# A change to a kernel

A Trainium2 kernel in raw Bass. Each change is traced through the code before it is run; then its result is given, and at the end why.

## The inputs

The reference program's inputs, by name, type and shape:

~~~text
x: float32 [4, 512, 256]
ctx_1024: float32 [4, 512, 256]
g_xattn: float32 [1]
g_ffn: float32 [1]
L0_xattn_Wq: float32 [256, 256]
L0_xattn_bq: float32 [256]
L0_xattn_Wk: float32 [256, 256]
L0_xattn_bk: float32 [256]
L0_xattn_Wv: float32 [256, 256]
L0_xattn_bv: float32 [256]
L0_xattn_Wo: float32 [256, 256]
L0_xattn_bo: float32 [256]
L0_ffn_w_router: float32 [256, 8]
L0_ffn_fc1_w: float32 [8, 256, 512]
L0_ffn_fc2_w: float32 [8, 256, 256]
L0_ffn_gate_w: float32 [256, 512]
L0_ffn_up_w: float32 [256, 512]
L0_ffn_down_w: float32 [512, 256]
~~~

## The kernel

This version passes the check below. Parts that the changes do not touch are left out, as marked.

~~~python
from contextlib import ExitStack
import concourse.bass as bass
from concourse import mybir
P = 128
ALU = mybir.AluOpType
ACT = mybir.ActivationFunctionType
AX = mybir.AxisListType
F32 = mybir.dt.float32
BF16 = mybir.dt.bfloat16
U32 = mybir.dt.uint32
I32 = mybir.dt.int32
def flamingo_layer(nc, x, ctxT, g_xattn, g_ffn, WqT, bq, WkT, bk, WvT, bv, WoT, bo,
                   w_router, fc1_w, fc2_w, gate_w, up_w, down_w, out):
    B, S, D = x.shape
    H = 16
    DK = D // H
    T = B * S
    NT = T // P
    TB = S // P
    DC = D // P
# ... lines 21 to 23 left out
    ISH = gate_w.shape[1]
    IC = ISH // P
    G = 4
    NG = H // G
    GROUPS = B * NG
# ... lines 29 to 33 left out
    VW = 2 * DK
    VS = DK + 1
    VROW = (H - 1) * VS + VW
    UR = 32
# ... lines 38 to 56 left out
    with ExitStack() as stack:
# ... lines 58 to 64 left out
        before = sb("before", [P, P])
        ones = sb("ones", [P, P])
        W = {n: sb(f"w_{n}", [P, DC, D]) for n in "qkvo"}
        wr = sb("wr", [P, DC, 32])
        LT = sb("LT", [P, 2, P])
        wgate = sb("wgate", [P, DC, ISH])
        wup = sb("wup", [P, DC, ISH])
        wdown = sb("wdown", [P, IC, D])
# ... lines 73 to 80 left out
        tg = sb("tg", [P, 2])
        X = sb("X", [P, NT, D])
# ... lines 83 to 93 left out
        PS = stack.enter_context(nc.psum_tensor("PS", [P, 8, 512], F32))
        fc1 = R3[:, :].rearrange("p (c e n) -> p c e n", c=DC, e=E)
        XN = R2[:, 0:2048].rearrange("p (s t d) -> p s t d", s=2, t=TB)
        XNT = R2[:, 2048:4096].rearrange("p (s c n) -> p s c n", s=2, c=DC)
        CT = R2[:, 4096:6144].rearrange("p (s c n) -> p s c n", s=2, c=DC)
# ... lines 99 to 103 left out
        PT = R2[:, :].rearrange("p (k h n) -> p k h n", k=TB, h=G)
        VA = R4[:, 0:NT * VROW].rearrange("p (t w) -> p t w", t=NT)
        OT = [R4[:, NT * VROW + 512 * i:NT * VROW + 512 * (i + 1)] for i in range(2)]
# ... lines 107 to 110 left out
        H2T = R1[:, 0:4096].rearrange("p (c n) -> p c n", c=DC)
        SG = R2[:, 4096:5120].rearrange("p (s n) -> p s n", s=2)
        HS = R1[:, 4096:8192].rearrange("p (s c n) -> p s c n", s=2, c=IC)
        XG = R4[:, 3072:3072 + UN * DT].rearrange("p (s d) -> p s d", s=UN)
        XGT = R4[:, 768:1536].rearrange("p (s d) -> p s d", s=UN)
        HE = R4[:, 1536:2304].rearrange("p (s d) -> p s d", s=UN)
        HET = R4[:, 2304:3072].rearrange("p (s d) -> p s d", s=UN)
# ... lines 118 to 121 left out
        GA = R3[:, :].rearrange("p (t k d) -> p t k d", t=NT, k=2)
        LG = sb("LG", [P, NT, E])
        mx8 = sb("mx8", [P, NT, 8])
        ix8 = sb("ix8", [P, NT, 8], U32)
        ixf = sb("ixf", [P, NT, 2])
        io8 = sb("io8", [P, E])
        io16 = sb("io16", [P, NT])
# ... lines 129 to 133 left out
        OH = sb("OH", [P, NT, 2, E])
        OHS = sb("OHS", [P, NT, E])
        PRE = sb("PRE", [P, NT + 1, E])
        RK = sb("RK", [P, TB, E])
        PM = sb("PM", [P, NT, 2, E])
        posf = sb("posf", [P, NT, 2])
        pos = sb("pos", [P, NT, 2], U32)
# ... lines 141 to 143 left out
        cnt_gt = sb("cnt_gt", [P, E, NT])
# ... lines 145 to 161 left out
        sc = sb("sc", [P, 4, NT])
        scg = sb("scg", [P, 2, NT])
        w_in = {n: sem(f"w_in_{n}") for n in ("q", "k", "v", "o", "router", "shared", "fc1", "fc2", "bias", "small")}
# ... lines 165 to 184 left out
        st_done, exp_done, pv_done, ot_ready = sem("st_done"), sem("exp_done"), sem("pv_done"), sem("ot_ready")
        ot_t, rden_ready, ctx_ready = sem("ot_t"), sem("rden_ready"), sem("ctx_ready")
        ct_t, wo_done, x1_ready = (sem(n) for n in ("ct_t", "wo_done", "x1_ready"))
        ctt_ready, h2t_ready = sems("ctt_ready", DC), sems("h2t_ready", DC)
        wr_zero, lt_done, lt_ready = sem("wr_zero"), sem("lt_done"), sem("lt_ready")
        tg_bo_ready, x_biased = sem("tg_bo_ready"), sem("x_biased")
        h2_ready, h2_t, lg_done, lg_ready = (sem(n) for n in ("h2_ready", "h2_t", "lg_done", "lg_ready"))
# ... lines 192 to 195 left out
        gu_done, silu_ready, hs_ready, down_done, base_ready = (sem(n) for n in ("gu_done", "silu_ready", "hs_ready", "down_done", "base_ready"))
# ... lines 197 to 201 left out
        tile_ready, out_done = sem("tile_ready"), sem("out_done")
# ... lines 203 to 214 left out
        EARLY = 6 * G
        EARLY_V = ((0, 0, 0, 0), (0, 0, 0, 0), (0, 0, 0, 0), (1, 1, 1, 1))
        EARLY_J = ((0, 0, 0, 0), (0, 0, 0, 0), (2, 2, 2, 2), (2, 2, 3, 3))
        def smax_schedule(i, kt):
            s = 4 * i + 6 + kt
            return s if s < GROUPS * G else None
        OUT_AT = TB + 1
        M2_AT = 2 * TB + 2
        BE = B - 2
        COMBINED = ((0, 0, 0, 8), (2, 2, 2, 2))
        TAIL = TB * GROUPS - 6
        WARM = 16
        USERS = [("ctx_t", 0, 0), ("ctx_t", 0, 1), ("wo", 0, 0), ("wo", 0, 1), ("ctx_t", 1, 0), ("ctx_t", 1, 1),
# ... lines 228 to 235 stand in the diff
            if n >= IC * BE:
# ... lines 237 to 243 stand in the diff
            if n < 7:
                return (7, 6)[n % 2]
            if n < 12:
                return (7, 1)[n % 2]
            return (6, 4, 5)[n % 3] if n < EARLY else 3 + n % 3
        def max_user(n):
            users = [m for m in range(n) if smax_bank(m) == smax_bank(n)]
            return users[-1] + 1 if users else 0
        def v_bank(b, h):
            return ((0, 6), (6, 7), (6, 0), (6, 0))[b][h]
        def ctt(b, c):
            return CTT[:, b % 2, c, :]
        @block.sync
        def _(sp):
            sp.dma_start(CT[:, 0, :, :], ctxT[:, 0:S].rearrange("(c p) n -> p c n", p=P)).then_inc(ct_in[0], 16)
            sp.dma_start(W["k"][:, :, :], WkT.rearrange("(c p) n -> p c n", p=P)).then_inc(w_in["k"], 16)
            sp.dma_start(W["q"][:, :, :], WqT.rearrange("(c p) n -> p c n", p=P)).then_inc(w_in["q"], 16)
            sp.dma_start(CT[:, 1, :, :], ctxT[:, S:2 * S].rearrange("(c p) n -> p c n", p=P)).then_inc(ct_in[1], 16)
            for b in range(1, B):
                if b == 2:
                    sp.wait_ge(x_in[0], 16)
                sp.dma_start(X[:, b * TB:(b + 1) * TB, :], x[b].rearrange("(t p) d -> p t d", p=P)).then_inc(x_in[b], 16)
            sp.dma_start(bv_col[:, :], bv.rearrange("(c p) -> p c", p=P), allow_slow_non_contiguous=True)\
              .then_inc(w_in["small"], 16)
            for t_, src in ((gates[:, 0:1], g_xattn), (gates[:, 1:2], g_ffn), (bo_row[:, :], bo)):
                sp.dma_start(t_, src.partition_broadcast(P)).then_inc(w_in["small"], 16)
            sp.dma_start(W["o"][:, :, :], WoT.rearrange("(c p) n -> p c n", p=P)).then_inc(w_in["o"], 16)
# ... lines 271 to 279 left out
            def load_group(i):
                b, g = divmod(i, NG)
                if i >= NG:
                    sp.wait_ge(st_done, G * TB * (i - NG + 1))
                rows = slice(g * G * DK, (g + 1) * G * DK)
                for t in range(TERMS):
                    sp.dma_start(QS[g][t * DK:(t + 1) * DK, :, :],
                                 q_scr[b, Q_PART[t], rows, :].rearrange("(h d) n -> d h n", h=G)).then_inc(ld_group[g], 16)
                    sp.dma_start(KST[g][t * DK:(t + 1) * DK, :, :],
                                 k_scr[b, K_PART[t], rows, :].rearrange("(h d) n -> d h n", h=G)).then_inc(ld_group[g], 16)
# ... lines 290 to 305 left out
            for i in range(GROUPS):
                if i + 3 < GROUPS:
                    load_group(i + 3)
                if i + 1 < GROUPS:
                    load_max(i + 1)
                if i == 1:
                    for t_, src in ((wgate, gate_w), (wup, up_w), (wdown, down_w)):
                        sp.dma_start(t_[:, :, :], src.rearrange("(c p) n -> p c n", p=P)).then_inc(w_in["shared"], 16)
                    sp.wait_ge(wr_zero, 1)
                    sp.dma_start(wr[:, :, 0:E], w_router.rearrange("(c p) n -> p c n", p=P)).then_inc(w_in["router"], 16)
                if 2 <= i < 2 + E // 2:
                    e = slice(2 * (i - 2), 2 * (i - 1))
                    for c in range(DC):
                        sp.dma_start(fc1[:, c, e, :], fc1_w[e, c * P:(c + 1) * P, :].rearrange("e p n -> p e n"))\
                          .then_inc(w_in["fc1"], 16)
                    for c in range(IE // P):
                        sp.dma_start(fc2[:, c, e, :], fc2_w[e, c * P:(c + 1) * P, :].rearrange("e p n -> p e n"))\
                          .then_inc(w_in["fc2"], 16)
# ... lines 324 to 330 left out
            def rows_at(register, count, last):
                return bass.ds(sp.snap(register, min_val=0, max_val=last - count), count)
# ... lines 333 to 340 left out
            sp.wait_ge(scattered, 16 * 2 * NT)
# ... lines 342 to 350 left out
            for j in range(UN, SLOTS):
                if mixed(j):
                    sp.wait_ge(table_ready, 5)
                    for g, w in enumerate(units(MIXED_AT.index(j))):
                        sp.reg_load(unit_rows[g], unit_row[0:1, w:w + 1])
                else:
                    w = table_column(j)
                    sp.reg_load(load_row[j % UN], row[0:1, w:w + 1])
                sp.wait_ge(xg_t, j - UN + 1)
                sp.wait_ge(dest_ready, j - UN + 1)
                if mixed(j):
                    load_units(j)
                else:
                    load_whole(j)
            for u in range(UN):
                sp.wait_ge(y_out[u], 16 * len(range(u, SLOTS, UN)))
            for b in range(B):
# ... lines 368 to 382 stand in the diff
            nc.gpsimd.memset(before[:, :], 1.0).then_inc(const_ready, 1)
            nc.gpsimd.memset(ones[:, :], 1.0).then_inc(consts, 1)
            nc.gpsimd.memset(minus_half[:, :], -0.5).then_inc(consts, 1)
            nc.gpsimd.memset(ZERO[:, 0:D], 0.0).then_inc(zero_ready, 1)
            nc.gpsimd.memset(ZERO[:, D:D + 1], 16.0 * T).then_inc(zero_ready, 1)
            nc.gpsimd.memset(ZERO[:, D + 1:DT], -1.0).then_inc(zero_ready, 1)
            nc.gpsimd.iota(spill[:, :], [[P, SLOTS]], base=2 * T, channel_multiplier=1,
                           allow_small_or_imprecise_dtypes=True).then_inc(tokens_in, 1)
            nc.gpsimd.iota(CH[:, :, D], [[2 * P, NT]], base=0, channel_multiplier=2,
                           allow_small_or_imprecise_dtypes=True).then_inc(tokens_in, 1)
            pool.wait_ge(const_ready, 2)
# ... lines 394 to 399 left out
            nc.gpsimd.iota(io16[:, :], [[P, NT]], base=P, channel_multiplier=0,
# ... lines 401 to 420 left out
            for b in range(B):
# ... lines 422 to 426 left out
                if b == 0:
                    pool.wait_ge(w_in["small"], 64)
                    for c in range(DC):
                        nc.gpsimd.tensor_scalar(bv_wide[:, c, :], ones[:, :], bv_col[:, c:c + 1], None, ALU.mult).then_inc(bv_ready, 1)
                    pool.wait_ge(bv_ready, DC)
                if b == B - 1:
                    pool.wait_ge(scaled, 3)
                    nc.gpsimd.tensor_scalar(tg_bo[:, :], bo_row[:, :], tg[:, 0:1], None, ALU.mult).then_inc(bo_scaled, 1)
# ... lines 435 to 461 left out
            pool.wait_ge(xn_ready, NT)
            pool.wait_ge(tg_bo_ready, 1)
            for t in range(NT):
                nc.gpsimd.tensor_tensor(X[:, t, :], X[:, t, :], tg_bo[:, :], ALU.add).then_inc(x_biased, 1)
# ... lines 466 to 479 left out
        def _(act):
            act.dma_start(W["v"][:, :, :], WvT.rearrange("(c p) n -> p c n", p=P)).then_inc(w_in["v"], 16)
            act.dma_start(X[:, 0:TB, :], x[0].rearrange("(t p) d -> p t d", p=P)).then_inc(x_in[0], 16)
            for t_, src in ((bias_qk[:, 0, :], bq), (bias_qk[:, 1, :], bk)):
                act.dma_start(t_, src).then_inc(w_in["bias"], 16)
# ... lines 485 to 492 left out
            act.wait_ge(w_in["bias"], 32)
# ... lines 494 to 496 left out
            act.wait_ge(w_in["q"], 16)
# ... lines 498 to 516 left out
            def m_first(i):
# ... lines 518 to 520 left out
                nc.scalar.copy(mparts[:, i % 2, 0, :], PS[0:G * TB, 7, 0:P]).then_inc(m1_ready, 1)
            def load_context(b):
                act.wait_ge(v_done, 2 * (b - 1))
                act.dma_start(CT[:, b % 2, :, :], ctxT[:, b * S:(b + 1) * S].rearrange("(c p) n -> p c n", p=P)).then_inc(ct_in[b % 2], 16)
# ... lines 525 to 549 left out
            act.wait_ge(w_in["small"], 64)
            nc.scalar.activation(tg[:, :], gates[:, :], ACT.Tanh).then_inc(scaled, 1)
            def out_copy(i):
# ... lines 553 to 555 left out
                nc.scalar.copy(OT[i % 2], PS[:, 6, :]).then_inc(ot_ready, 1)
# ... lines 557 to 561 left out
            def h2t_first(b):
                act.wait_ge(h2_t, 2 * b + 1)
                nc.scalar.copy(H2T[:, 0, b * S:(b + 1) * S], PS[:, bank("h2_t", b, 0), :]).then_inc(h2t_ready[0], 1)
            for i in range(GROUPS):
                for kt in range(TB):
                    for j in range(G):
                        act.wait_ge(st_done, G * (TB * i + kt) + j + 1)
                        if i:
                            act.wait_ge(pv_done, TB * (i - 1) + kt + 1)
                        nc.scalar.activation(PT[:, kt, j, :], PS[:, (G * (TB * i + kt) + j) % 3, :], ACT.Exp).then_inc(exp_done, 1)
# ... lines 572 to 583 left out
            def silu(b, c):
                n = IC * b + c
                act.wait_ge(gu_done, n + 1)
                if n >= 2:
                    act.wait_ge(hs_ready, n - 1)
                nc.scalar.activation(SG[:, n % 2, :], PS[:, gu_bank(n, 0), :], ACT.Silu).then_inc(silu_ready, 1)
# ... lines 590 to 604 left out
            nc.scalar.copy(XGT[:, 0, :], PS[:, 0, 0:D]).then_inc(xgt_ready, 1)
# ... lines 606 to 624 left out
            for j in range(SLOTS):
# ... lines 626 to 629 left out
                if j + 1 < SLOTS:
                    act.wait_ge(xg_t, j + 2)
                    nc.scalar.copy(XGT[:, (u + 1) % UN, :], PS[:, 0, 0:D]).then_inc(xgt_ready, 1)
# ... lines 633 to 645 left out
        def _(dve):
            def layernorm(b, n0):
                sl = slice(b * TB, (b + 1) * TB)
                for t in range(TB):
                    nc.vector.bn_stats(stats[:, b * TB + t, :], X[:, b * TB + t, :]).then_inc(ln_stats, 1)
# ... lines 651 to 654 left out
                nc.vector.tensor_scalar(var_eps[:, sl], mv[:, sl, 1], EPS, None, ALU.add).then_inc(ln_ve, 1)
            def normalise(b, n0, dst, ready):
                dve.wait_ge(ln_rstd, n0 + b + 1)
                for t in range(TB):
                    tt = b * TB + t
                    nc.vector.tensor_scalar(dst(t), X[:, tt, :], mv[:, tt, 0:1], rstd[:, tt:tt + 1],
                                            ALU.subtract, ALU.mult).then_inc(ready, 1)
            def one_max(n):
# ... lines 663 to 667 left out
                nc.vector.tensor_reduce(nmax[:, i % 2, j * TB + qt:j * TB + qt + 1], PS[:, smax_bank(n), :], AX.X,
                                        ALU.max, negate=True).then_inc(max_ready, 1)
            early = iter(range(EARLY))
            def early_max(count):
                for _ in range(count):
                    one_max(next(early))
            def m_second(i):
                dve.wait_ge(m1_ready, i + 1)
                nc.vector.tensor_tensor(mparts[:, i % 2, 1, :], PS[0:G * TB, 7, 0:P], mparts[:, i % 2, 0, :],
                                        ALU.subtract).then_inc(m2_ready, 1)
            def rest(b, j):
# ... lines 679 to 681 left out
                nc.vector.scalar_tensor_tensor(out=REST[:, j, :], in0=PS[:, qk_bank(b, j), :],
                                               scalar=bias_sc[:, 1 - j // 2, j % 2:j % 2 + 1], in1=QP[:, j, 0, :],
                                               op0=ALU.add, op1=ALU.subtract).then_inc(rest_ready, 1)
# ... lines 685 to 720 left out
            def denominators(i):
# ... lines 722 to 724 left out
                o = PS[:, 7, :].rearrange("p (q h w) -> p q h w", q=TB, h=G)
                nc.vector.reciprocal(rden[:, i % 2, :, :], o[:, :, :, DK]).then_inc(rden_ready, 1)
            def head_out(i):
                b, g = divmod(i, NG)
                dve.wait_ge(rden_ready, i + 1)
                o = PS[:, 7, :].rearrange("p (q h w) -> p q h w", q=TB, h=G)
                nc.vector.tensor_tensor(
                    CH[:, b * TB:(b + 1) * TB, g * G * DK:(g + 1) * G * DK].rearrange("p q (h w) -> p q h w", h=G),
                    o[:, :, :, 0:DK], rden[:, i % 2, :, :].unsqueeze(3).to_broadcast([P, TB, G, DK]),
                    ALU.mult).then_inc(ctx_ready, 1)
            def bias_row():
                dve.wait_ge(bo_scaled, 1)
                dve.wait_ge(bvo_done, 1)
                nc.vector.scalar_tensor_tensor(out=tg_bo[:, :], in0=PS[:, 7, 0:D], scalar=tg[:, 0:1], in1=tg_bo[:, :],
                                               op0=ALU.mult, op1=ALU.add).then_inc(tg_bo_ready, 1)
# ... lines 740 to 744 left out
            def residual(b):
                dve.wait_ge(x_biased, TB * (b + 1))
                for h in range(2):
                    dve.wait_ge(wo_done, 2 * b + h + 1)
                    tt = slice(b * TB + 2 * h, b * TB + 2 * h + 2)
                    nc.vector.scalar_tensor_tensor(out=X[:, tt, :], in0=PS[:, bank("wo", b, h), :].rearrange("p (t d) -> p t d", t=2),
                                                   scalar=tg[:, 0:1], in1=X[:, tt, :], op0=ALU.mult, op1=ALU.add)\
# ... lines 752 to 755 left out
            def h2t_second(b):
                dve.wait_ge(h2_t, 2 * b + 2)
                dve.wait_ge(st_done, G * TB * (GROUPS - 1 + b // 2))
                nc.vector.tensor_copy(H2T[:, 1, b * S:(b + 1) * S], PS[:, bank("h2_t", b, 1), :]).then_inc(h2t_ready[1], 1)
            def logits(b):
                dve.wait_ge(lg_done, b + 1)
                nc.vector.tensor_copy(LG[:, b * TB:(b + 1) * TB, :],
                                      PS[:, bank("router", b), P:2 * P].rearrange("p (t w) -> p t w", t=TB)[:, :, 0:E])\
                    .then_inc(lg_ready, 1)
            def logits_turned(b):
# ... lines 766 to 768 left out
                nc.vector.tensor_copy(LT[:, b % 2, :], PS[:, bank("router", b), 0:P]).then_inc(lt_ready, 1)
            def hidden(b, c):
                n = IC * b + c
                dve.wait_ge(silu_ready, n + 1)
                if b >= 2:
                    dve.wait_ge(down_done, 2 * (b - 1))
                nc.vector.tensor_tensor(HS[:, b % 2, c, :], SG[:, n % 2, :], PS[:, gu_bank(n, 1), :], ALU.mult)\
                    .then_inc(hs_ready, 1)
            def shared_out(b, h):
                dve.wait_ge(down_done, 2 * b + h + 1)
                tt = slice(b * TB + 2 * h, b * TB + 2 * h + 2)
# ... lines 780 to 785 stand in the diff
                ins.then_inc(dve_route, 1)
                dve.wait_ge(dve_route, chain[0])
            def many(instructions):
                for ins in instructions:
                    chain[0] += 1
                    ins.then_inc(dve_route, 1)
                dve.wait_ge(dve_route, chain[0])
            def choose(b):
                tiles = range(b * TB, (b + 1) * TB)
                sl = slice(b * TB, (b + 1) * TB)
                dve.wait_ge(lg_ready, b + 1)
# ... lines 797 to 799 left out
                step(nc.vector.tensor_copy(CH[:, sl, D + 1], ixf[:, sl, 0]))
                step(nc.vector.tensor_tensor(OH[:, sl, :, :], io8[:, :].unsqueeze(1).unsqueeze(1).to_broadcast([P, TB, 2, E]),
                                             ixf[:, sl, :].unsqueeze(3).to_broadcast([P, TB, 2, E]), ALU.is_equal))
                step(nc.vector.tensor_tensor(OHS[:, sl, :], OH[:, sl, 0, :], OH[:, sl, 1, :], ALU.add))
                for t in tiles:
                    ins = nc.vector.tensor_tensor(PRE[:, t + 1, :], PRE[:, t, :], OHS[:, t, :], ALU.add)
# ... lines 806 to 810 left out
            def place(b):
                sl = slice(b * TB, (b + 1) * TB)
                dve.wait_ge(ranked, b + 1)
                step(nc.vector.tensor_tensor(RK[:, :, :], PS[:, bank("rank", b), 0:TB * E].rearrange("p (t e) -> p t e", t=TB),
                                             ecap[:, :].unsqueeze(1).to_broadcast([P, TB, E]), ALU.add))
                step(nc.vector.tensor_tensor(PM[:, sl, :, :], OH[:, sl, :, :],
                                             RK[:, :, :].unsqueeze(2).to_broadcast([P, TB, 2, E]), ALU.mult))
                step(nc.vector.tensor_reduce(posf[:, sl, :], PM[:, sl, :, :], AX.X, ALU.add))
                nc.vector.tensor_copy(pos[:, sl, :], posf[:, sl, :]).then_inc(placed, 1)
                dve.wait_ge(placed, b + 1)
            def tabulate():
                dve.wait_ge(counted, 1)
                total = PS[:, bank("count", 0), 0:E]
                step(nc.vector.tensor_tensor(cnt_gt[:, :, :], total.unsqueeze(2).to_broadcast([P, E, NT]),
                                             io16[:, :].unsqueeze(1).to_broadcast([P, E, NT]), ALU.is_ge))
                nc.vector.tensor_tensor(pad[:, :], PS[0:1, bank("count", 0), 0:E], ecap[0:1, :], ALU.add).then_inc(table_ready, 1)
                step(nc.vector.tensor_reduce(tl[:, 0, :], cnt_gt[:, :, :], AX.X, ALU.add))
                many([nc.vector.scalar_tensor_tensor(out=rest_of[:, :], in0=tl[:, 0, :], scalar=-float(P), in1=total,
                                                     op0=ALU.mult, op1=ALU.add),
                      nc.vector.tensor_scalar(hop[:, 0, :], tl[0:1, 0, :], -float(P), float(CAP), ALU.mult, ALU.add)])
# ... lines 831 to 833 left out
                many([nc.vector.tensor_tensor(ge[0:1, 1, 0:WHOLE, :], ge[0:1, 0, 0:WHOLE, :],
                                              hop[:, 0, :].unsqueeze(1).to_broadcast([1, WHOLE, E]), ALU.mult),
                      nc.vector.tensor_reduce(eidf[:, 0:WHOLE], ge[:, 0, 0:WHOLE, :], AX.X, ALU.add)])
                step(nc.vector.tensor_reduce(rowf[:, 0:WHOLE], ge[0:1, 1, 0:WHOLE, :], AX.X, ALU.add))
                nc.vector.scalar_tensor_tensor(out=row[:, :], in0=io40[0:1, :], scalar=float(P), in1=rowf[:, 0:WHOLE],
                                               op0=ALU.mult, op1=ALU.add).then_inc(table_ready, 1)
                nc.vector.tensor_scalar(eid[:, :], eidf[0:1, 0:WHOLE], float(E - 1), None, ALU.min).then_inc(table_ready, 1)
            def summed(rows):
                for n, d in enumerate((1, 2, 4)):
                    many([nc.vector.tensor_copy(rows[:, n + 1, 0:d], rows[:, n, 0:d]),
                          nc.vector.tensor_tensor(rows[:, n + 1, d:E], rows[:, n, d:E], rows[:, n, 0:E - d], ALU.add)])
            def tabulate_units():
                dve.wait_ge(units_io, 4 + UP)
                dve.wait_ge(table_ready, 3)
                many([nc.vector.tensor_tensor(rest_gt[:, :, :], rest_of[:, :].unsqueeze(2).to_broadcast([P, E, UP]),
                                              io4[:, :].unsqueeze(1).to_broadcast([P, E, UP]), ALU.is_gt),
                      nc.vector.tensor_scalar(capped[:, :], tl[:, 3, :], float(WHOLE), float(P), ALU.min, ALU.mult)])
                many([nc.vector.tensor_reduce(un[:, 1, :], rest_gt[:, :, :], AX.X, ALU.add),
                      nc.vector.tensor_copy(taken[:, 0:1], capped[:, 0:1]),
                      nc.vector.tensor_tensor(taken[:, 1:E], capped[:, 1:E], capped[:, 0:E - 1], ALU.subtract)])
                step(nc.vector.scalar_tensor_tensor(out=un[:, 2, :], in0=tl[:, 0, :], scalar=float(UP), in1=un[:, 1, :],
                                                    op0=ALU.mult, op1=ALU.add))
                step(nc.vector.scalar_tensor_tensor(out=un[:, 0, :], in0=taken[:, 0:E], scalar=-1.0 / UR, in1=un[:, 2, :],
                                                    op0=ALU.mult, op1=ALU.add))
                many([nc.vector.tensor_scalar(hop[:, 1, :], un[0:1, 0, :], -float(UR), float(CAP), ALU.mult, ALU.add),
                      nc.vector.tensor_tensor(hop[:, 2, :], taken[0:1, 1:E + 1], taken[0:1, 0:E], ALU.subtract)])
                step(nc.vector.tensor_tensor(hop[:, 0, :], hop[:, 1, :], hop[:, 2, :], ALU.add))
# ... lines 861 to 865 left out
                many([nc.vector.tensor_reduce(eidf[:, WHOLE:SLOTS], gem[:, :, :], AX.X, ALU.add),
                      nc.vector.tensor_reduce(ueidf[:, :], ge[0:1, 0, :, :], AX.X, ALU.add),
                      nc.vector.tensor_tensor(ge[0:1, 1, :, :], ge[0:1, 0, :, :],
                                              hop[:, 0, :].unsqueeze(1).to_broadcast([1, UP * MIXED, E]), ALU.mult)])
                step(nc.vector.tensor_reduce(rowf[:, :], ge[0:1, 1, :, :], AX.X, ALU.add))
                nc.vector.scalar_tensor_tensor(out=unit_row[:, :], in0=rowf[:, :], scalar=taken[0:1, 0:1],
                                               in1=unit_io[:, 1, :], op0=ALU.add, op1=ALU.add).then_inc(table_ready, 1)
                nc.vector.tensor_scalar(unit_eid[:, :], ueidf[:, :], float(E - 1), None, ALU.min).then_inc(table_ready, 1)
            def tail(n):
# ... lines 875 to 879 left out
                if n == 2:
                    ctt_second(1)
                    normalised(0)
# ... lines 883 to 885 left out
                if n == 4:
                    h2t_second(0)
                    ctt_second(2)
                    normalised(1)
# ... lines 890 to 895 left out
            def normalised(b):
                normalise(b, B, lambda t: CH[:, b * TB + t, 0:D], h2_ready)
            dve.wait_ge(consts, 9)
            for i in range(GROUPS):
                for kt in range(TB):
# ... lines 901 to 903 left out
                    for qt in range(TB):
# ... lines 905 to 912 left out
                        if TB * kt + qt == M2_AT and i + 1 < GROUPS:
                            m_second(i + 1)
                    tail(TB * i + kt - TAIL)
            h2t_second(1)
            place(0)
            denominators(GROUPS - 1)
            head_out(GROUPS - 1)
            normalised(2)
            hidden(0, 0)
            logits_turned(1)
            logits(1)
            choose(1)
            ctt_second(3)
# ... lines 926 to 950 stand in the diff
            tabulate_units()
            for h in range(2):
                shared_out(1, h)
            dve.wait_ge(exp_sc, 1)
            step(nc.vector.tensor_scalar(sc[:, 2, :], sc[:, 1, :], 1.0, None, ALU.add))
            step(nc.vector.reciprocal(sc[:, 3, :], sc[:, 2, :]))
            step(nc.vector.tensor_tensor(sc[:, 0, :], sc[:, 1, :], sc[:, 3, :], ALU.mult))
            step(nc.vector.tensor_scalar(scg[:, 0, :], sc[:, 3, :], tg[:, 1:2], None, ALU.mult))
            step(nc.vector.tensor_scalar(scg[:, 1, :], sc[:, 0, :], tg[:, 1:2], None, ALU.mult))
            def slot_result(it, u):
                dve.wait_ge(y_done, it * UN + u + 1)
                wait(dve, y_out[u], it * 16)
                nc.vector.tensor_copy(YE[:, u, :], PS[:, 5 + u, 0:D]).then_inc(y_ready, 1)
            def destination(j):
                u = j % UN
                dve.wait_ge(xg_in[u], rows_in(j))
                nc.vector.scalar_tensor_tensor(out=destf[:, j:j + 1], in0=XG[:, u, D + 1:DT], scalar=eidf[:, table_column(j):table_column(j) + 1],
                                               in1=XG[:, u, D:D + 1], op0=ALU.not_equal, op1=ALU.add).then_inc(token_of, 1)
# ... lines 969 to 988 left out
            for j in range(SLOTS):
# ... lines 990 to 992 left out
                nc.vector.tensor_tensor(HE[:, u, :], SE[:, u, :], PS[:, 1 + u, IE:I2], ALU.mult).then_inc(he_ready, 1)
# ... lines 994 to 1005 left out
            def combine(t):
                dve.wait_ge(ga_in[t // TB], 16)
                dve.wait_ge(base_ready, 2 * min(t // TB + 1, B - 1))
                nc.vector.scalar_tensor_tensor(out=X[:, t, :], in0=GA[:, t, 0, :], scalar=scg[:, 0, t:t + 1],
                                               in1=X[:, t, :], op0=ALU.mult, op1=ALU.add).then_inc(combined, 1)
                dve.wait_ge(combined, t + 1)
                nc.vector.scalar_tensor_tensor(out=X[:, t, :], in0=GA[:, t, 1, :], scalar=scg[:, 1, t:t + 1],
                                               in1=X[:, t, :], op0=ALU.mult, op1=ALU.add).then_inc(tile_ready, 1)
            tiles = iter(range(NT))
            def combine_next(count):
                for _ in range(count):
                    combine(next(tiles))
            for b, tiles_after in zip(range(BE, B), COMBINED):
                for c in range(IC):
                    hidden(b, c)
                    if c == 0 and b > BE:
                        for h in range(2):
# ... lines 1023 to 1030 stand in the diff
            pe.wait_ge(consts, 1)
            for _ in range(WARM):
                mm(PS[:, 7, 0:P], ones[:, :], ones[:, :], start=True, stop=True)
            pe.wait_ge(consts, 3)
            def rows_transpose(b):
                for c in range(DC):
                    pe.wait_ge(xn_ready, TB * (b + 1))
                    if b:
                        pe.wait_ge(xnt_ready, 2 * b)
                    pe.wait_ge(va_ready, 2 * b if b == B - 1 else 1)
                    for t in range(TB):
                        last = nc.tensor.transpose(PS[:, c, t * P:(t + 1) * P], XN[:, b % 2, t, c * P:(c + 1) * P], ident[:, :])
                    last.then_inc(xt_done, 1)
            def scores_for_max(n):
                s, qt = divmod(n, TB)
                i, j = divmod(s, G)
# ... lines 1047 to 1062 left out
                mm(PS[:, smax_bank(n), :], QS[g][0:KS, j, qt * P:(qt + 1) * P], KST[g][0:KS, j, :],
                   start=True, stop=True).then_inc(smax_done, 1)
            def max_transpose(i):
                pe.wait_ge(max_ready, TB * G * (i + 1))
# ... lines 1067 to 1070 left out
                nc.tensor.transpose(PS[0:G * TB, 7, 0:P], nmax[:, i % 2, :], ident[:, :]).then_inc(mt_done, 1)
            early = iter(range(EARLY))
            def early_scores(count):
                for _ in range(count):
                    scores_for_max(next(early))
            def value_rows(b, h):
                pe.wait_ge(w_in["v"], 16)
# ... lines 1078 to 1084 left out
                for t in (2 * h, 2 * h + 1):
                    for c in range(DC):
                        last = mm(PS[:, v_bank(b, h), (t % 2) * D:(t % 2 + 1) * D], CT[:, b % 2, c, t * P:(t + 1) * P],
                                  W["v"][:, c, :], start=(c == 0), stop=(c == DC - 1))
                    if t % 2:
                        last.then_inc(v_done, 1)
                    early_scores(EARLY_V[b][t])
            def chunk(b, j):
# ... lines 1093 to 1100 left out
                if j < 2:
                    pe.wait_ge(w_in["k"], 16)
# ... lines 1103 to 1105 left out
                for c in range(DC):
                    last = mm(PS[:, qk_bank(b, j), :], w[:, c, (j % 2) * P:(j % 2 + 1) * P], src[:, b % 2, c, :],
                              start=(c == 0), stop=(c == DC - 1))
                last.then_inc(qk_done, 1)
# ... lines 1110 to 1133 left out
            def values(i, kt):
                b, g = divmod(i, NG)
                pe.wait_ge(exp_done, G * (TB * i + kt + 1))
                if kt == 0 and i:
                    pe.wait_ge(ot_ready, i)
# ... lines 1139 to 1141 left out
                for j in range(G):
                    last = mm(PS[32 * j:32 * j + VW, 6, :], VA[:, b * TB + kt, (g * G + j) * VS:(g * G + j) * VS + VW], PT[:, kt, j, :],
                              start=(kt == 0), stop=(kt == TB - 1), tile_position=(0, 32 * j))
                last.then_inc(pv_done, 1)
            def out_transpose(i):
                pe.wait_ge(ot_ready, i + 1)
                pe.wait_ge(m2_ready, min(i + 2, GROUPS))
                wait(pe, ctx_ready, i)
                for qt in range(TB):
                    last = nc.tensor.transpose(PS[:, 7, qt * P:(qt + 1) * P], OT[i % 2][:, qt * P:(qt + 1) * P], ident[:, :])
                last.then_inc(ot_t, 1)
            def bank_free(kind, b, part=0):
                n = USERS.index((kind, b, part))
                if n < 3:
                    pe.wait_ge(max_ready, G * TB * GROUPS)
# ... lines 1157 to 1162 left out
                if kind == "h2_t":
                    pe.wait_ge(h2t_ready[part], b + 1)
                if kind == "router":
                    pe.wait_ge(lg_ready, b + 1)
                if kind == "rank":
                    pe.wait_ge(placed, b + 1)
            def ctx_transpose(b):
                pe.wait_ge(ctx_ready, NG * (b + 1))
                for c in range(DC):
                    bank_free("ctx_t", b, c)
                    for t in range(TB):
                        last = nc.tensor.transpose(PS[:, bank("ctx_t", b, c), t * P:(t + 1) * P],
                                                   CH[:, b * TB + t, c * P:(c + 1) * P], ident[:, :])
                    last.then_inc(ct_t, 1)
            def out_projection(b, halves=(0, 1)):
                pe.wait_ge(w_in["o"], 16)
                for c in range(DC):
                    pe.wait_ge(ctt_ready[c], b + 1)
                for h in halves:
                    bank_free("wo", b, h)
                    for t in range(2):
                        for c in range(DC):
                            last = mm(PS[:, bank("wo", b, h), t * D:(t + 1) * D],
                                      ctt(b, c)[:, (2 * h + t) * P:(2 * h + t + 1) * P],
                                      W["o"][:, c, :], start=(c == 0), stop=(c == DC - 1))
                    last.then_inc(wo_done, 1)
            def h2_transpose(b):
                pe.wait_ge(h2_ready, TB * (b + 1))
                for c in range(DC):
                    bank_free("h2_t", b, c)
                    for t in range(TB):
                        last = nc.tensor.transpose(PS[:, bank("h2_t", b, c), t * P:(t + 1) * P],
                                                   CH[:, b * TB + t, c * P:(c + 1) * P], ident[:, :])
                    last.then_inc(h2_t, 1)
            def router(b):
                pe.wait_ge(w_in["router"], 16)
                for c in range(DC):
                    pe.wait_ge(h2t_ready[c], b + 1)
                bank_free("router", b)
                for t in range(TB):
                    for c in range(DC):
                        last = mm(PS[32 * t:32 * (t + 1), bank("router", b), 0:P], wr[:, c, :],
                                  H2T[:, c, b * S + t * P:b * S + (t + 1) * P],
                                  start=(c == 0), stop=(c == DC - 1), tile_position=(0, 32 * t))
                last.then_inc(lt_done, 1)
            def router_rows(b):
                pe.wait_ge(lt_ready, b + 1)
                nc.tensor.transpose(PS[:, bank("router", b), P:2 * P], LT[:, b % 2, :], ident[:, :]).then_inc(lg_done, 1)
            def rank(b):
                sl = slice(b * TB, (b + 1) * TB)
                at = PS[:, bank("rank", b), 0:TB * E]
                pe.wait_ge(chosen, b + 1)
                bank_free("rank", b)
                mm(at, before[:, :], OHS[:, sl, :].rearrange("p t e -> p (t e)"), start=True, stop=False)
                mm(at, ones[:, :], PRE[:, sl, :].rearrange("p t e -> p (t e)"), start=False, stop=True).then_inc(ranked, 1)
            def bias_product():
                pe.wait_ge(bv_ready, DC)
                pe.wait_ge(w_in["o"], 16)
                pe.wait_ge(m2_ready, 1)
                for c in range(DC):
                    last = mm(PS[:, 7, 0:D], bv_wide[:, c, :], W["o"][:, c, :], start=(c == 0), stop=(c == DC - 1))
                last.then_inc(bvo_done, 1)
            def tail(n):
# ... lines 1226 to 1236 left out
                if n == 5:
                    router(0)
                    out_projection(2, (0,))
                    router_rows(0)
# ... lines 1241 to 1243 left out
            for i in range(GROUPS):
# ... lines 1245 to 1248 left out
                def scores(kt, j):
                    n = G * (TB * i + kt) + j
                    if n >= 3:
                        pe.wait_ge(exp_done, n - 2)
                    mm(PS[:, n % 3, :], KST[g][0:KM, j, kt * P:(kt + 1) * P], QS[g][0:KM, j, :],
                       start=True, stop=True).then_inc(st_done, 1)
                for kt in range(TB):
# ... lines 1256 to 1267 left out
                    if kt == 1 and i:
                        out_transpose(i - 1)
                    mx[2]()
                    if kt == 2 and i + 1 < GROUPS:
                        max_transpose(i + 1)
                    scores(kt, 3)
                    mx[3]()
                    if i == 0 and kt == 0:
                        bias_product()
                    tail(TB * i + kt - TAIL)
            values(GROUPS - 1, TB - 1)
# ... lines 1279 to 1315 stand in the diff
                pe.wait_ge(placed, B)
                bank_free("count", 0)
                mm(PS[:, bank("count", 0), 0:E], ones[:, :], PRE[:, NT, :], start=True, stop=True).then_inc(counted, 1)
            assert BE == 2 and IC == 4
            gate_up(0, 0)
            router(1)
            ctx_transpose(3)
            router_rows(1)
            gate_up(0, 1)
# ... lines 1325 to 1343 stand in the diff
            pe.wait_ge(w_in["fc2"], 16 * (IE // P) * E // 2)
            pe.wait_ge(table_ready, 3)
            expert1 = [pe.alloc_register(f"expert1_{u}") for u in range(UN)]
            expert2 = [pe.alloc_register(f"expert2_{u}") for u in range(UN)]
            def expert_of(register):
                return bass.ds(pe.snap(register, min_val=0, max_val=E - 1), 1)
            def load_expert(register, j):
                if not mixed(j):
                    w = table_column(j)
                    pe.reg_load(register, eid[0:1, w:w + 1])
            def transpose_rows(j):
# ... lines 1355 to 1357 left out
                for c in range(DC):
                    last = nc.tensor.transpose(PS[:, 0, c * P:(c + 1) * P], XG[:, u, c * P:(c + 1) * P], ident[:, :])
                last.then_inc(xg_t, 1)
            def transpose_hidden(j):
# ... lines 1362 to 1364 left out
                for c in range(IE // P):
                    last = nc.tensor.transpose(PS[:, 4, c * P:(c + 1) * P], HE[:, u, c * P:(c + 1) * P], ident[:, :])
                last.then_inc(he_t, 1)
            def first_product(j):
# ... lines 1369 to 1371 left out
                if mixed(j):
# ... lines 1373 to 1375 left out
                    for c in range(DC):
                        for g in range(UP):
                            last = mm(PS[UR * g:UR * (g + 1), 1 + u, :], XGT[:, u, c * P + UR * g:c * P + UR * (g + 1)],
                                      FU1[:, g, c, :], start=(c == 0), stop=(c == DC - 1), tile_position=(0, UR * g))
                else:
                    e = expert_of(expert1[u])
                    for c in range(DC):
                        last = mm(PS[:, 1 + u, :], XGT[:, u, c * P:(c + 1) * P], fc1[:, c, e, :],
                                  start=(c == 0), stop=(c == DC - 1))
                last.then_inc(h1_done, 1)
            def second_product(j):
# ... lines 1387 to 1389 left out
                if mixed(j):
# ... lines 1391 to 1393 left out
                    for c in range(IE // P):
                        for g in range(UP):
                            last = mm(PS[UR * g:UR * (g + 1), 5 + u, 0:D], HET[:, u, c * P + UR * g:c * P + UR * (g + 1)],
                                      FU2[:, g, c, :], start=(c == 0), stop=(c == IE // P - 1), tile_position=(0, UR * g))
                else:
                    e = expert_of(expert2[u])
                    for c in range(IE // P):
                        last = mm(PS[:, 5 + u, 0:D], HET[:, u, c * P:(c + 1) * P], fc2[:, c, e, :],
                                  start=(c == 0), stop=(c == IE // P - 1))
                last.then_inc(y_done, 1)
# ... lines 1404 to 1406 left out
            down_part(BE - 1, IC - 1, 2)
            down_part(BE - 1, IC - 1, 3)
            for j in range(SLOTS):
# ... lines 1410 to 1418 left out
                if j == UN - 1:
                    pe.wait_ge(base_ready, 2 * BE)
# ... lines 1421 to 1424 left out
            gate_up(BE, 0)
# ... lines 1426 to 1430 left out
            for b in range(BE, B):
                for c in range(IC):
                    if (b, c) != (BE, 0):
                        gate_up(b, c)
# ... lines 1435 to 1439 left out
def kernel(**inputs):
# ... lines 1441 to 1444 left out
    B, S, D = a['x'].shape
    laid = [
        a['x'],
        a['ctx_1024'].reshape(B * S, D).T,
# ... lines 1449 to 1464 left out
~~~

## The check

Each version is built for the chip and then run in the instruction-level simulator with its race detector on. The run must end, and the outputs must be finite and agree with the reference within bounds. A version can fail by a data race, a semaphore race, a deadlock, NaN or inf, wrong values, a read of memory that it has not written, or a refusal by the build. The simulator fills memory that was never written with NaN and refuses most reads of bytes that still belong to an earlier tile. The race detector takes semaphore waits and drains, with what follows from them, as order. Queue order serves between TensorE's matmuls and transposes, except in the row-tile case below; on another engine it does not order a compute instruction's write after an earlier compute instruction's read, whatever the distance. It also counts as data races, when nothing orders them, two engines on one PSUM bank and 32-partition quadrant, reads included; two matmuls from different row tiles of one tiling mode into one bank and quadrant; and two Pool instructions in which different Q7 cores both read or both write the same 16 partitions, the cores being counted from each operand's start partition. A wait on an engine's compute instruction covers its earlier compute instructions. Most reads of SBUF or PSUM bytes last written under another tensor's name are refused, padding included.

## Change 1, to the kernel above

~~~diff
--- before.py
+++ after.py
@@ -228,8 +228,8 @@
                  ("wo", 1, 0), ("wo", 1, 1), ("h2_t", 0, 0), ("h2_t", 0, 1), ("ctx_t", 2, 0), ("ctx_t", 2, 1),
                  ("router", 0, 0), ("wo", 2, 0), ("wo", 2, 1), ("h2_t", 1, 0), ("h2_t", 1, 1), ("rank", 0, 0),
                  ("router", 1, 0), ("ctx_t", 3, 0), ("ctx_t", 3, 1), ("rank", 1, 0), ("wo", 3, 0), ("wo", 3, 1),
-                 ("h2_t", 2, 0), ("h2_t", 2, 1), ("router", 2, 0), ("h2_t", 3, 0), ("h2_t", 3, 1),
-                 ("rank", 2, 0), ("router", 3, 0), ("rank", 3, 0), ("count", 0, 0)]
+                 ("h2_t", 2, 0), ("h2_t", 2, 1), ("router", 2, 0), ("rank", 2, 0), ("h2_t", 3, 0), ("h2_t", 3, 1),
+                 ("router", 3, 0), ("rank", 3, 0), ("count", 0, 0)]
         def bank(kind, b, part=0):
             return 3 + USERS.index((kind, b, part)) % 3
         def gu_bank(n, k):
@@ -237,7 +237,9 @@
                 return n % 2 + 2 * k
             if n % 2 == 0:
                 return k
-            return (2, 6)[k] if n < IC else 2 + k
+            return (2, 6)[k] if n < IC + 2 else 2 + k
+        def down_bank(b, t):
+            return 6 + t // 2 if b < B - 1 else 4 + t
         def qk_bank(b, j):
             return 2 + j if b < B - 1 or j < 2 else j - 2
         def smax_bank(n):
@@ -368,15 +370,15 @@
                 sp.dma_start(GA[:, b * TB:(b + 1) * TB, :, :].rearrange("p t k d -> p t (k d)"),
                              token_y[2 * b * S:2 * (b + 1) * S, :].rearrange("(t p k) d -> p t (k d)", p=P, k=2))\
                   .then_inc(ga_in[b], 16)
-            for n in range(NT // 2):
+            for n in range((NT - TB) // 2):
                 b, h = divmod(n, 2)
-                if b < B - 1:
-                    sp.wait_ge(tile_ready, 2 * n + 2)
-                else:
-                    sp.wait_ge(base_ready, n + 1)
+                sp.wait_ge(tile_ready, 2 * n + 2)
                 sp.dma_start(out[b, 2 * h * P:2 * (h + 1) * P, :].rearrange("(t p) d -> p t d", p=P),
                              X[:, 2 * n:2 * n + 2, :]).then_inc(out_done, 16)
-            sp.wait_ge(out_done, 16 * (NT // 2))
+            for t in range(TB):
+                sp.wait_ge(base_ready, 2 * (B - 1) + t + 1)
+                sp.dma_start(out[B - 1, t * P:(t + 1) * P, :], X[:, NT - TB + t, :]).then_inc(out_done, 16)
+            sp.wait_ge(out_done, 16 * ((NT - TB) // 2 + TB))
         @block.gpsimd
         def _(pool):
             nc.gpsimd.memset(ident[:, :], 0.0).then_inc(const_ready, 1)
@@ -780,6 +782,11 @@
                 nc.vector.scalar_tensor_tensor(out=X[:, tt, :], in0=PS[:, 6 + h, :].rearrange("p (t d) -> p t d", t=2),
                                                scalar=tg[:, 1:2], in1=X[:, tt, :], op0=ALU.mult, op1=ALU.add)\
                     .then_inc(base_ready, 1)
+            def shared_tile(t):
+                dve.wait_ge(down_done, 2 * (B - 1) + t + 1)
+                nc.vector.scalar_tensor_tensor(out=X[:, NT - TB + t, :], in0=PS[:, down_bank(B - 1, t), 0:D],
+                                               scalar=tg[:, 1:2], in1=X[:, NT - TB + t, :], op0=ALU.mult, op1=ALU.add)\
+                    .then_inc(base_ready, 1)
             chain = [0]
             def step(ins):
                 chain[0] += 1
@@ -926,25 +933,25 @@
             place(1)
             hidden(0, 1)
             residual(3)
+            h2t_second(2)
             statistics(3)
-            h2t_second(2)
-            normalised(3)
             logits_turned(2)
-            hidden(0, 2)
             logits(2)
             choose(2)
+            hidden(0, 2)
+            normalised(3)
+            place(2)
+            hidden(0, 3)
             h2t_second(3)
-            hidden(0, 3)
-            place(2)
             logits_turned(3)
             hidden(1, 0)
             logits(3)
             choose(3)
             nc.vector.tensor_tensor(sc[:, 0, :], mx8[:, :, 1], mx8[:, :, 0], ALU.subtract).then_inc(gap_ready, 1)
+            hidden(1, 1)
             place(3)
-            hidden(1, 1)
+            hidden(1, 2)
             tabulate()
-            hidden(1, 2)
             for h in range(2):
                 shared_out(0, h)
             hidden(1, 3)
@@ -1023,8 +1030,8 @@
                             shared_out(b - 1, h)
                     combine_next(tiles_after[c])
             dve.wait_ge(tile_ready, NT)
-            for h in range(2):
-                shared_out(B - 1, h)
+            for t in range(TB):
+                shared_tile(t)
         @block.tensor
         def _(pe):
             mm = nc.tensor.matmul
@@ -1279,37 +1286,46 @@
             h2_transpose(1)
             rank(0)
             out_transpose(GROUPS - 1)
+            def gate_or_up(b, c, k):
+                n = IC * b + c
+                if k == 0:
+                    if n == 0:
+                        pe.wait_ge(w_in["shared"], 48)
+                        pe.wait_ge(exp_done, G * TB * GROUPS)
+                    if n == 1:
+                        pe.wait_ge(ot_ready, GROUPS)
+                    if n == IC + 3:
+                        pe.wait_ge(lg_ready, B)
+                    if c == 0:
+                        for d in range(DC):
+                            pe.wait_ge(h2t_ready[d], b + 1)
+                    if n >= 2:
+                        pe.wait_ge(hs_ready, n - 1)
+                w = (wgate, wup)[k]
+                for d in range(DC):
+                    last = mm(PS[:, gu_bank(n, k), :], w[:, d, c * P:(c + 1) * P], H2T[:, d, b * S:(b + 1) * S],
+                              start=(d == 0), stop=(d == DC - 1))
+                if k == 1:
+                    last.then_inc(gu_done, 1)
             def gate_up(b, c):
-                n = IC * b + c
-                if n == 0:
-                    pe.wait_ge(w_in["shared"], 48)
-                    pe.wait_ge(exp_done, G * TB * GROUPS)
-                if n == 1:
-                    pe.wait_ge(ot_ready, GROUPS)
-                if n == IC + 1:
-                    pe.wait_ge(lg_ready, B)
-                if c == 0:
-                    for d in range(DC):
-                        pe.wait_ge(h2t_ready[d], b + 1)
-                if n >= 2:
-                    pe.wait_ge(hs_ready, n - 1)
-                for k, w in enumerate((wgate, wup)):
-                    for d in range(DC):
-                        last = mm(PS[:, gu_bank(n, k), :], w[:, d, c * P:(c + 1) * P], H2T[:, d, b * S:(b + 1) * S],
-                                  start=(d == 0), stop=(d == DC - 1))
-                last.then_inc(gu_done, 1)
+                gate_or_up(b, c, 0)
+                gate_or_up(b, c, 1)
             def down_part(b, c, t):
                 if b and c == 0:
                     pe.wait_ge(base_ready, 2 * (b - 1) + t // 2 + 1)
-                last = mm(PS[:, 6 + t // 2, (t % 2) * D:(t % 2 + 1) * D], HS[:, b % 2, c, t * P:(t + 1) * P],
-                          wdown[:, c, :], start=(c == 0 and t % 2 == 0), stop=(c == IC - 1), skip_group_check=True)
-                if t % 2 and c == IC - 1:
+                half = t % 2 if b < B - 1 else 0
+                last = mm(PS[:, down_bank(b, t), half * D:(half + 1) * D], HS[:, b % 2, c, t * P:(t + 1) * P],
+                          wdown[:, c, :], start=(c == 0 and half == 0), stop=(c == IC - 1), skip_group_check=True)
+                if c == IC - 1 and (t % 2 or b == B - 1):
                     last.then_inc(down_done, 1)
             def down(b, open_parts=0):
                 for c in range(IC):
                     pe.wait_ge(hs_ready, IC * b + c + 1)
                     if b == 0:
                         pe.wait_ge(ctx_ready, GROUPS)
+                        pe.wait_ge(hs_ready, IC + 2)
+                    if b == 0 and c == 1:
+                        count()
                     for t in range(TB - (open_parts if c == IC - 1 else 0)):
                         down_part(b, c, t)
             def count():
@@ -1325,19 +1341,20 @@
             rank(1)
             out_projection(3)
             h2_transpose(2)
-            gate_up(0, 2)
+            gate_or_up(0, 2, 0)
             router(2)
+            gate_or_up(0, 2, 1)
+            router_rows(2)
             gate_up(0, 3)
-            router_rows(2)
+            rank(2)
+            gate_or_up(1, 0, 0)
             h2_transpose(3)
-            gate_up(1, 0)
-            rank(2)
+            gate_or_up(1, 0, 1)
             router(3)
+            gate_up(1, 1)
             router_rows(3)
-            gate_up(1, 1)
+            gate_up(1, 2)
             rank(3)
-            gate_up(1, 2)
-            count()
             down(0)
             gate_up(1, 3)
             pe.wait_ge(w_in["fc1"], 16 * DC * E // 2)
~~~

### Trace

1. The hunks, in order.
- `USERS`: `("rank", 2, 0)` moves ahead of `("h2_t", 3, ·)`. This alters banks 3 to 5 and the predecessors of the late users.
- `gu_bank`: n=5 moves to banks 2 and 6; n=7 keeps 2 and 3. New `down_bank`: 6 + t//2 for b<3, 4+t for b=3.
- SP: the last batch is stored in four tiles on `base_ready` 7 to 10, and the final `out_done` changes.
- DVE: new `shared_tile` on PSUM banks 4 to 7; mid-section order changed; tail calls `shared_tile`.
- PE: `gate_up` is split into two halves; the `lg_ready` wait moves from n=5 to n=7; `down_part` uses `down_bank`; `down(0)` gains `hs_ready` 6 and calls `count()` at c=1.
- PE: mid-section order changed.

2. `USERS` counted: router 2 is 26, rank 2 is 27, h2_t 3 is 28 and 29, router 3 is 30, rank 3 is 31, count is 32. By `3 + USERS.index(...) % 3` the banks are 5, 3, 4, 5, 3, 4, 5. Predecessors three places back: rank 2 follows h2_t(2,0); h2_t(3,0) follows h2_t(2,1); h2_t(3,1) follows router 2; router 3 follows rank 2; rank 3 follows h2_t(3,0); count follows h2_t(3,1). The release waits printed in `bank_free` for h2_t, router and rank cover these six. Lines 1157-1162, where the predecessor is presumably chosen, are left out. PE issue order is h2_transpose(2), router(2), rank(2), h2_transpose(3), router(3), rank(3), count. It matches the list, so bank reuse is in list order.

3. Does `gu_bank` collide? n=1,3,5 use 2 and 6; n=0,2,4,6 use 0 and 1; n=7 uses 2 and 3. n=5 waits `hs_ready` 4, so `hidden(0,3)` has read bank 6 and the silu before it has read bank 2. Bank 3 for n=7: its last users are rank 2, then router 3. `logits(3)` is the last reader of router 3, and `if n == IC + 3: pe.wait_ge(lg_ready, B)` waits for it. n=5 no longer touches bank 3, so moving the wait loses nothing. n=7's bank 2 is covered by `hs_ready` 6.

4. Bank 6 passes from up(n=5) to `down(0)`. The reader is `hidden(1,1)`, the sixth `hs_ready`. `pe.wait_ge(hs_ready, IC + 2)` is 6, before the first `down_part(0,0,0)`. Bank 7 needs `ctx_ready` GROUPS, which is kept. Closed.

5. Do the split halves disturb accumulation? `gate_or_up(0,2,0)` closes its group in bank 0 before `router(2)` writes bank 5; k=1 then fills bank 1. `gu_done` comes only from k=1, so silu sees both. For (1,0), the k=0 half waits `h2t_ready` at least 2 for batch 1, and `h2_transpose(3)` in the middle uses banks 4 and 5. These touch disjoint banks, and queue order covers PE against itself. The router's output column tiles contract over all 128 rows, so no second row tile appears.

6. Cycle check, DVE against PE.
- `residual(3)` needs `out_projection(3)`, whose `ctt_ready` comes from `ctt_second(3)`, earlier on DVE. `h2_transpose(2)` then needs place(1) and residual(3), and `h2t_second(2)` follows.
- `logits_turned(2)` needs `router(2)`. PE reaches it after a half needing `hs_ready` 1. `logits(2)` needs `router_rows(2)`, needing `lt_ready` 3, already given.
- `choose(2)`, `hidden(0,2)` with `gu_done` 3, and `normalised(3)` need nothing later from PE. `place(2)` needs `rank(2)`, which follows `gate_up(0,3)` with `hs_ready` 2.
- `gate_or_up(1,0,0)` needs `hs_ready` 3, from `hidden(0,2)`. `h2_transpose(3)` needs `h2_ready` 16, then `h2t_ready[1]` 3 and `lg_ready` 3: all earlier on DVE.
- `hidden(0,3)`, `h2t_second(3)`; `router(3)` needs these and `placed` 3. `logits_turned(3)` follows.

7. Continuing: `hidden(1,0)` needs `gu_done` 5, issued before `router(3)`. `gate_up(1,1)` needs `hs_ready` 4; `router_rows(3)` needs `lt_ready` 4; `logits(3)`, `choose(3)`. `gate_up(1,2)` needs 5, from `hidden(1,0)`. `rank(3)` needs `chosen` 4. DVE does `hidden(1,1)`, then `place(3)`, then `hidden(1,2)` with `gu_done` 7. `down(0)` has `hs_ready` 6 and `placed` 4. `tabulate` needs `counted`, produced at c=1. `shared_out(0)` needs c=2,3 with `hs_ready` 3 and 4. `gate_up(1,3)` needs `hs_ready` 6; `hidden(1,3)` comes last. No cycle between these two queues.

8. ACT order (590-604) is left out and unchanged. Would it block? With silu in n order and `h2t_first(3)` anywhere after `silu(0,2)`, nothing blocks: h2_transpose(3) does not need `hidden(0,3)`. If it came before `silu(0,2)`, `normalised(3)` behind `hidden(0,2)` would stall; no printed line shows such an order. The producer of `ln_rstd` for batch 3 already had to finish before `place(2)` and `hidden(0,2)` in the old order, so it cannot depend on them.

9. `count()` in the middle of `down(0)`: is the name bound? `def count()` executes before `down(0)` is called. Its matmul starts a group in bank 5 while groups in 6 and 7 are open. The PSUM page of the Trainium skill says `first_mm` clears only the bank containing the output, so the open sums survive.

10. `down_part` for b=3: half=0, banks 4,5,6,7, `start` at c=0 in each, columns 0:D. `down_done` gains one per tile at c=3, totals 7 to 10; `shared_tile` waits 6+t+1. For b<3, the flag at half 0 clears the bank and half 1 overwrites its clear columns, as before.

11. Are banks 4 and 5 free at `down_part(3,0,0)`? It waits `base_ready` 5, from `shared_out(2,0)`. DVE issues that after every `slot_result` copy of bank 5, and a wait covers the engine's earlier instructions. Bank 4 held HE transposes; the HET copy must precede the matmul of `second_product`, whose waits (1387-1389) are left out. PE has issued all of those, and DVE has waited `y_done` for them. Bank 6 (t=2) and bank 7 (t=3) wait `base_ready` 6, past both `shared_out(2,·)` reads. Gate banks for n≥8 are 0 to 3, so they are disjoint.

12. `shared_tile`: one PSUM input, SBUF X and a `[P,1]` scalar, legal for VectorE. X tiles 12 to 15 are final for `combine` through `dve.wait_ge(tile_ready, NT)`. DVE reads bank 4+t while PE may finish another bank, so there is no bank conflict. `base_ready` reaches 10.

13. SP: n=0..5 waits `tile_ready` up to 12; the tiles wait 7 to 10; `out_done` is 16·(6+4)=160, which ten DMAs give. Other users: `combine` asks `base_ready` at most 6 and `hidden(3,·)` asks `down_done` 4. Both are still met by the b<3 counts.

14. DVE reordering of data: RK reuse is separated by `step` and `placed` waits; `normalised(3)` writes CH batch 3 after `residual(3)` waited `wo_done`, past the ctx transposes. No write lost its wait.

15. Riskiest new access: the write of banks 4 and 5 in the last `down`, closed by `base_ready` 5, and bank 6 in `down(0)`, closed by `hs_ready` 6. The residual doubt is only the unseen ACT order. The forecast is a pass.

Verdict before the run: it passes the check (chance of passing: 86 in 100).

### Result

The version passed the check. It also gave the right result on a Trainium2 chip.

## Why change 1 passed

A near version failed with a data race:

~~~text
PsumBankConflict: PSUM bank conflict (core 0): DVE READ(PS) and the earlier PE WRITE(PS) both use PSUM bank 6, partitions 0-31, and nothing orders them: the earlier instruction is PE instruction #1609 and engine DVE is only synchronized with PE instructions through #1608.
Prior Instruction I-9461 :  PE Matmult out=[dt.float32@PS_set+3328:[[4096, 128], [1, 256]]] in=[dt.float32@wdown_set+768:[[1024, 128], [1, 256]], dt.float32@R1_set+7808:[[8192, 128], [1, 128]]] start_tensor_calc=False stop_tensor_calc=True tile_size=(128, 128) tile_position=(0, 0)  update:S[down_done]++1
[cut]
~~~

From that version to this one:

~~~diff
--- before.py
+++ after.py
@@ -239,4 +239,6 @@
                 return k
             return (2, 6)[k] if n < IC + 2 else 2 + k
+        def down_bank(b, t):
+            return 6 + t // 2 if b < B - 1 else 4 + t
         def qk_bank(b, j):
             return 2 + j if b < B - 1 or j < 2 else j - 2
@@ -783,5 +785,5 @@
             def shared_tile(t):
                 dve.wait_ge(down_done, 2 * (B - 1) + t + 1)
-                nc.vector.scalar_tensor_tensor(out=X[:, NT - TB + t, :], in0=PS[:, 6 + t // 2, (t % 2) * D:(t % 2 + 1) * D],
+                nc.vector.scalar_tensor_tensor(out=X[:, NT - TB + t, :], in0=PS[:, down_bank(B - 1, t), 0:D],
                                                scalar=tg[:, 1:2], in1=X[:, NT - TB + t, :], op0=ALU.mult, op1=ALU.add)\
                     .then_inc(base_ready, 1)
@@ -1312,6 +1314,7 @@
                 if b and c == 0:
                     pe.wait_ge(base_ready, 2 * (b - 1) + t // 2 + 1)
-                last = mm(PS[:, 6 + t // 2, (t % 2) * D:(t % 2 + 1) * D], HS[:, b % 2, c, t * P:(t + 1) * P],
-                          wdown[:, c, :], start=(c == 0 and t % 2 == 0), stop=(c == IC - 1), skip_group_check=True)
+                half = t % 2 if b < B - 1 else 0
+                last = mm(PS[:, down_bank(b, t), half * D:(half + 1) * D], HS[:, b % 2, c, t * P:(t + 1) * P],
+                          wdown[:, c, :], start=(c == 0 and half == 0), stop=(c == IC - 1), skip_group_check=True)
                 if c == IC - 1 and (t % 2 or b == B - 1):
                     last.then_inc(down_done, 1)
~~~

The easiest place to break is the last batch's split drain: `shared_tile(t)` starts once `down_done` reaches 7 + t, while TensorE may still be finishing the later tiles. What keeps it right is `return 6 + t // 2 if b < B - 1 else 4 + t`. In the last batch, tiles 0 to 3 get banks 4, 5, 6 and 7, so a drained tile never shares a bank with one still being written. Batches 0 to 2 keep two tiles per bank, but `down_done` rises there only after the odd tile.

The near version signalled per tile yet kept two tiles per bank. Its matmul I-9461 writes at `PS_set+3328` = 6·512 + 256, reads `R1_set+7808` = 4096 + 2048 + 3·512 + 128 and uses `wdown_set+768` = 3·256. That is b=3, c=3, t=1, bank 6, second half. DVE was synchronised only through PE #1608. The reader is likely `shared_tile(0)` on the first half of that bank, after `down_done` 7. Different columns do not help. The rule is in the message and in the PSUM page: two engines on one bank and quadrant collide.

Banks 4 and 5 are safe to write because `down_part` first waits for `base_ready` 5. DVE gives it after its `slot_result` reads, which cover bank 5. Bank 4 held the HE transposes: `slot_result` waits for `y_done`, and the HET copy should come before that through the left-out waits of `second_product`.

The trace in hindsight. Step 12 decided it: with step 10's banks 4, 5, 6, 7, DVE reads bank 4+t while PE may finish another. The near version's race is what that step excludes, though step 15 ranks the first writes of banks 4 and 5 as riskiest.

Step 15 is false in "The residual doubt is only the unseen ACT order": step 2 also rested on the left-out predecessor choice in `bank_free`, and step 11 on the left-out waits of `second_product`.

Step 8 is false in "anywhere after `silu(0,2)`, nothing blocks": `router(3)` waits for `h2t_ready[0]` 4 from `h2t_first(3)`, and `gate_up(1, 1)` stands behind it on TensorE, so `h2t_first(3)` placed after `silu(1,1)`, which needs `gu_done` 6, would deadlock.

The pass settles these open doubts in the simulator: the ACT order of step 8 gives no deadlock, and the unseen waits leave no race. The chip result was right too. The recounted banks, `down_done` 7 to 10, `base_ready` up to 10 and `out_done` 160 all hold.

To carry over. When a PSUM drain is split so that a reader is released per tile, check that no tile still being written by TensorE shares the drained tile's bank and quadrant, even in other columns.
